# Two cross-attention blocks, a ternary feed-forward and a gated feed-forward layer

A Trainium2 kernel in raw Bass, and a series of changes to it. Each change is traced through the code, then its result is given.

The kernel runs a first cross-attention, a ternary-weight feed-forward, a second cross-attention in loops over `B` and `PAIRS`, and a gated feed-forward on weights rounded from `w8`. Many matmul operands are split into a high and a low part: ScalarE writes the high part with an activation, and VectorE or GpSimd subtracts it from the source to get the low part. The second attention's weights pass through the two halves of `stage` as `NS` = 10 pieces (`wk`, `wv`, four parts of `wq`, four of `wo`), loaded by the sync engine and split under `split_hi` and `split_lo`; the same halves then carry the `w8` pieces. Every engine has its own program, and only counted semaphores order one engine against another.

## The inputs

The reference program's inputs, by name, type and shape:

~~~text
x: float32 [4, 256, 256]
ctx_1024: float32 [4, 256, 128]
mask_BxS2_bf1: bool [4, 256]
L0_xattn_Wq: float32 [128, 128]
L0_xattn_bq: float32 [128]
L0_xattn_Wk: float32 [128, 128]
L0_xattn_bk: float32 [128]
L0_ffn_w_norm: float32 [256]
L0_ffn_w_gv: float32 [2048, 256]
L0_ffn_w_out: float32 [256, 1024]
L1_xattn_Wq: float32 [256, 2048]
L1_xattn_Wk: float32 [128, 1024]
L1_xattn_Wv: float32 [128, 1024]
L1_xattn_Wo: float32 [2048, 256]
L1_ffn_gate_w: float32 [256, 768]
L1_ffn_up_w: float32 [256, 768]
L1_ffn_down_w: float32 [768, 256]
L1_ffn_gate_scale: float32 [768]
L1_ffn_up_scale: float32 [768]
L1_ffn_down_scale: float32 [256]
~~~

## The kernel

This version passes the check below. Parts that the changes do not touch are left out, as marked.

~~~python
from contextlib import ExitStack
import concourse.bass as bass
from concourse import mybir
P = 128
F32 = mybir.dt.float32
F32R = mybir.dt.float32r
BF16 = mybir.dt.bfloat16
I32 = mybir.dt.int32
U8 = mybir.dt.uint8
ALU = mybir.AluOpType
ACT = mybir.ActivationFunctionType
AX = mybir.AxisListType
EPS = 1e-5
ROUND = 1.5 * 2.0**23
MASKED = 1e30
FP8_STEP = 1.5 * 2.0**20
FP8_LEAST = 2.0**-6
FP8_OVER = 3.4028e38 / 460.0
def xattn_ffn_kernel(nc, x, ctxT, mask, wq0T, bq, wk0T, bk, w_norm, wgvT, woutT, wq, wk, wv, wo,
                     w8, gate_scale, up_scale, down_scale, out):
    T, D = x.shape
    C = ctxT.shape[0]
    B, S = mask.shape
    NT = T // P
    TB = NT // B
    KD = D // P
    SC = S // P
    HID = woutT.shape[0]
    KH = HID // P
    HEADS = wq.shape[1] // P
    PAIRS = wk.shape[1] // P
    INNER = gate_scale.shape[1] * P
    KI = INNER // P
    TOK = TB * P
    HALF = T // 2
    TH = HALF // P
    RING = 2
    CHUNK = 1024
    EIGHTS = PAIRS // 2
    PIECE = w8.shape[1] // (B * EIGHTS)
    SCALE = float(P) ** -0.5
# ... lines 42 to 47 left out
    with ExitStack() as ctx:
        def sem(name):
            return ctx.enter_context(nc.semaphore(name))
        def tile(stack, name, shape, dt=F32):
            return stack.enter_context(nc.sbuf_tensor(name, shape, dt))
# ... lines 53 to 157 left out
        pb = ctx.enter_context(nc.psum_tensor("pb", [P, 8, 512], F32))
        def bank(n):
            return pb[:, n, :]
        def bank16(n):
            return pb[:, n, :].bitcast(BF16)
        ld_w0, ld_wn, ld_mask, ld_scales = sem("ld_w0"), sem("ld_wn"), sem("ld_mask"), sem("ld_scales")
        ld_x = [sem(f"ld_x{b}") for b in range(B)]
        ld_wraw = [sem(f"ld_wraw{n}") for n in range(6)]
        ld_stage = [sem(f"ld_stage{n}") for n in range(2)]
        ld_eight = [sem(f"ld_eight{n}") for n in range(2)]
        stored = sem("stored")
        ident_zero, ident_done = sem("ident_zero"), sem("ident_done")
        filled = sem("filled")
        split_hi, split_lo = sem("split_hi"), sem("split_lo")
        w0hi_done, w0lo_done = sem("w0hi_done"), sem("w0lo_done")
        ld_ctx, ctx_hi_done, ctx_lo_done = [sem(f"ld_ctx{n}") for n in range(2)], sem("ctx_hi_done"), sem("ctx_lo_done")
        bn_done, mv_done = sem("bn_done"), sem("mv_done")
        ve1_done, ve2_done, ve3_done = sem("ve1_done"), sem("ve2_done"), sem("ve3_done")
        rstd1_done, rstd2_done, rstd3_done = sem("rstd1_done"), sem("rstd2_done"), sem("rstd3_done")
        qk_ps, qk_hi_done, qk_lo_done = sem("qk_ps"), sem("qk_hi_done"), sem("qk_lo_done")
        xn_done, xnT_ps, xnT_hi_done, xnT_lo_done = sem("xn_done"), sem("xnT_ps"), sem("xnT_hi_done"), sem("xnT_lo_done")
        e_ps, emax_done, exp1_done = sem("e_ps"), sem("emax_done"), sem("exp1_done")
        erec_done, norm1_done = sem("erec_done"), sem("norm1_done")
        aT_ps, aT_hi_done, aT_lo_done = sem("aT_ps"), sem("aT_hi_done"), sem("aT_lo_done")
        x1_ps, x1_done = sem("x1_ps"), sem("x1_done")
        wabs_done, wpart_done, wsum_ps, wmean_done = sem("wabs_done"), sem("wpart_done"), sem("wsum_ps"), sem("wmean_done")
        tern_sum, tern_clip, wgv8_done = sem("tern_sum"), sem("tern_clip"), sem("wgv8_done")
# ... lines 185 to 205 left out
        x4T_ps, x4T_hi_done, x4T_lo_done = sem("x4T_ps"), sem("x4T_hi_done"), sem("x4T_lo_done")
        g4_ps, u4_ps, silu4_done, fuse_done = sem("g4_ps"), sem("u4_ps"), sem("silu4_done"), sem("fuse_done")
        f_hi_done, f_lo_done, down_ps, dsc_done, y_done = sem("f_hi_done"), sem("f_lo_done"), sem("down_ps"), sem("dsc_done"), sem("y_done")
        WQ_PARTS = [(k, n) for n in range(HEADS * P // CHUNK) for k in range(KD)]
        SPLITS = [(wk, wk_hi[:], wk_lo[:]), (wv, wv_hi[:], wv_lo[:])]
        SPLITS += [(wq_v[:, k, n * CHUNK:(n + 1) * CHUNK], wq_hi[:, k, n * CHUNK:(n + 1) * CHUNK],
                    wq_lo[:, k, n * CHUNK:(n + 1) * CHUNK]) for k, n in WQ_PARTS]
        EARLY_SPLITS = len(SPLITS)
        HPC = CHUNK // D
        SPLITS += [(wo_v[:, h:h + HPC, :], wo_hi[:, h:h + HPC, :], wo_lo[:, h:h + HPC, :])
                   for h in range(0, HEADS, HPC)]
        NS = len(SPLITS)
        ABS_PARTS = 6
        ctx_raw = xb[:].rearrange("p t d -> p (t d)")[:, 0:B * S]
        CTX = B * S // 2
        def ctx_part(n):
            return slice(n * CTX, (n + 1) * CTX)
        def tiles(b):
            return slice(TB * b, TB * (b + 1))
        def kv_slot(i, k_tile, v_tile):
            if i % 2 == 0:
                return k_tile[:, (i // 2 + 1) % RING, :]
            return v_tile[:, ((i + 1) // 2) % RING, :, :].rearrange("p c n -> p (c n)")
        FREE8 = 2
        FREE = 1
        def staged(n):
            return stage[:, n % 2, :]
        def landed(eng, n):
            eng.wait_ge(ld_stage[n % 2], 16 * (n // 2 + 1))
        def as_f32(ap):
            return ap.bitcast(F32)
        block = ctx.enter_context(nc.Block())
        @block.sync
        def _(sp):
            for n in range(2):
                sp.dma_start(ctx_raw[:, ctx_part(n)], ctxT[:, ctx_part(n)]).then_inc(ld_ctx[n], 16)
            for b in range(B):
                sp.dma_start(xa[:, tiles(b), :], x_v[:, tiles(b), :]).then_inc(ld_x[b], 16)
            for n in range(4):
                sp.dma_start(wraw[:, n, :], wgv_v[:, n // 2, (n % 2) * CHUNK:(n % 2 + 1) * CHUNK]).then_inc(ld_wraw[n], 16)
            for n in range(2):
                sp.dma_start(wraw[:, 4 + n, :].rearrange("p (k n) -> p k n", n=D), wout_v[:, 4 * n:4 * n + 4, :]).then_inc(ld_wraw[4 + n], 16)
            sp.dma_start(wn[:], w_norm.rearrange("(a d) -> a d", a=1).broadcast_to([P, D])).then_inc(ld_wn, 16)
            sp.dma_start(dsc4[:], down_scale.rearrange("(a d) -> a d", a=1).broadcast_to([P, D])).then_inc(ld_scales, 16)
            for dst, src in ((gsc4, gate_scale), (usc4, up_scale)):
                sp.dma_start(dst[:], src).then_inc(ld_scales, 16)
            for n in range(NS):
                if n >= 2:
                    sp.wait_ge(split_hi, n - 1)
                    sp.wait_ge(split_lo, n - 1)
                dst = staged(n)
                if n >= EARLY_SPLITS:
                    dst = dst.rearrange("p (h d) -> p h d", d=D)
                sp.dma_start(dst, SPLITS[n][0]).then_inc(ld_stage[n % 2], 16)
            sp.wait_ge(split_hi, NS)
            sp.wait_ge(split_lo, NS)
            with sp.Fori(0, B) as b:
                for q in range(EIGHTS):
                    sp.wait_ge(sum8_done, b * EIGHTS + q + 1)
                    sp.dma_start(stage[:, q % 2, 0:PIECE], w8[:, bass.ds((b * EIGHTS + q) * PIECE, PIECE)]).then_inc(ld_eight[q % 2], 16)
            with sp.Fori(0, 2) as h:
                sp.wait_ge(y_done, (h + 1) * 2 + FREE)
                sp.dma_start(out_v[:, bass.ts(h, TH), :], xb[:, bass.ts(h, TH), :]).then_inc(stored, 16)
            sp.wait_ge(stored, 32)
        @block.gpsimd
        def _(pool):
            g = nc.gpsimd
            g.dma_start(mask_all[:, 0:B, 0:S], mask.rearrange("(a b) s -> a b s", a=1).broadcast_to([P, B, S])).then_inc(ld_mask, 16)
            g.memset(identf[:], 0.0).then_inc(ident_zero, 1)
            g.memset(nhalf[:], -0.5).then_inc(filled, 1)
            pool.wait_ge(ident_zero, 1)
            g.affine_select(out=identf[:], in_=identf[:], compare_op=ALU.not_equal, fill=1.0, base=0,
                            pattern=[[-1, P]], channel_multiplier=1).then_inc(ident_done, 1)
            pool.wait_ge(ident_done, 1)
            g.tensor_copy(identb[:], identf[:]).then_inc(ident_done, 1)
            def split(n):
                pool.wait_ge(split_hi, n + 1)
                raw, lo, hi = staged(n), SPLITS[n][2], SPLITS[n][1]
                if n >= EARLY_SPLITS:
                    raw = raw.rearrange("p (h d) -> p h d", d=D)
                g.tensor_tensor(lo, raw, as_f32(hi), ALU.subtract).then_inc(split_lo, 1)
            def power(planes, b, ve_done, rstd_done):
                pool.wait_ge(ve_done, b + 1)
                g.tensor_tensor(rstd[:, planes, tiles(b)], ve[:, planes, tiles(b)], nhalf[:, planes, tiles(b)], ALU.pow).then_inc(rstd_done, 1)
                pool.wait_ge(rstd_done, b + 1)
            def rows(dst, src, b, done):
                for t in range(TB):
                    tt = TB * b + t
                    g.tensor_scalar(dst[:, t, :], src[:, tt, :], nmean[:, tt:tt + 1], rstd[:, 0, tt:tt + 1],
                                    ALU.add, ALU.mult).then_inc(done, 1)
            def rows1(b):
                power(slice(0, 1), b, ve1_done, rstd1_done)
                if b >= 2:
                    pool.wait_ge(xnT_ps, b - 1)
                rows(xn1[:, b % 2, :, :], xa, b, xn_done)
            def probs1(b):
                pool.wait_ge(erec_done, b + 1)
                for t in range(SC):
                    g.tensor_scalar(pr[:, b % 2, t, :], pr[:, b % 2, t, :], erec[:, b, t:t + 1], 1.0,
                                    ALU.mult, ALU.mult).then_inc(norm1_done, 1)
            def base(b):
                power(slice(0, 2), b, ve2_done, rstd2_done)
                rows(xb[:, tiles(b), :], xa, b, h0_done)
                pool.wait_ge(h0_done, TB * (b + 1))
                g.tensor_tensor(xb[:, tiles(b), :], xb[:, tiles(b), :], xa[:, tiles(b), :], ALU.add).then_inc(base_done, 1)
            def quantised(b):
                pool.wait_ge(hr_done, b + 1)
                g.tensor_scalar(hq[:, b, :, :], gbuf[:, b % 2, :, :], -ROUND, 1.0, ALU.add, ALU.mult).then_inc(hq_done, 1)
            def ternary_out(n):
                pool.wait_ge(tern_clip, 4 + n + 1)
                g.tensor_scalar(wout8[:, 4 * n:4 * n + 4, :].rearrange("p k n -> p (k n)"), wraw[:, 4 + n, :], -ROUND, 1.0,
                                ALU.add, ALU.mult).then_inc(wout8_done, 1)
            pool.wait_ge(filled, 4)
            rows1(0)
            rows1(1)
# ... lines 321 to 333 left out
            def integers(j):
                if j >= 2:
                    pool.wait_ge(uqT_ps, j - 1)
                pool.wait_ge(ur_done, j + 1)
                g.tensor_scalar(uq[:, j % 2, :], ur[:], -ROUND, 1.0, ALU.add, ALU.mult).then_inc(uq_done, 1)
            def rows3(b):
                power(slice(0, 1), b, ve3_done, rstd3_done)
                if b >= 1:
                    pool.wait_ge(xT_ps, b)
                rows(xn3, xb, b, xn3_done)
            for j in range(NT):
                if j in (1, 2):
                    base(j + 1)
                integers(j)
                if j >= 4 and j % TB == 0:
                    rows3(j // TB - 2)
                if j in (1, 2):
                    quantised(j + 1)
                split(j + 1)
            rows3(B - 2)
            split(NS - 1)
            rows3(B - 1)
            def slots(b, b4):
                g.tensor_copy(cs_hi[:], as_f32(ctx_hi[:, bass.ts(b, S)])).then_inc(slot_done, 1)
                g.tensor_copy(cs_lo[:], as_f32(ctx_lo[:, bass.ts(b, S)])).then_inc(slot_done, 1)
            pool.wait_ge(xT_lo_done, B)
            slots(0, 0)
            pool.wait_ge(mask_step, 4)
            g.tensor_copy(mask_now[:], mask_all[:, 0, :]).then_inc(maskslot_done, 1)
            def normalise(count):
                pool.wait_ge(srec_done, count)
                pool.sem_inc(pool_passed, 1)
                for k in range(2):
                    g.tensor_scalar(sm[:, k, :], sm[:, k, :], srec[:, k:k + 1], mask_now[:, S:S + 1],
                                    ALU.mult, ALU.mult).then_inc(norm_done, 1)
            normalise(1)
            with pool.Fori(0, B) as b:
                for i in range(PAIRS):
                    if i == PAIRS - 2:
                        pool.wait_ge(kv_ps, b * PAIRS + PAIRS)
                        slots(b + 1, 0)
                    if i == PAIRS - 1:
                        pool.wait_ge(sm_done, b * (4 * PAIRS) + 4 * PAIRS)
                        pool.wait_ge(norm_done, b * (2 * PAIRS) + 2 * PAIRS)
                        pool.wait_ge(norm_v_done, b * (2 * PAIRS) + 2 * PAIRS)
                        g.tensor_copy(mask_now[:], mask_all[:, b + 1, :]).then_inc(maskslot_done, 1)
                    normalise(b * (2 * PAIRS) + 2 * (i + 1) + 1)
                    n = b * EIGHTS + i // 2
                    if i % 2 == 0:
                        pool.wait_ge(step8_done, n + 1)
                        g.tensor_tensor(sum8, stage[:, i // 2 % 2, 0:PIECE], step8, ALU.add).then_inc(sum8_done, 1)
                        pool.wait_ge(sum8_done, n + 1 + FREE8)
                        g.tensor_tensor(sum8, sum8, step8, ALU.subtract).then_inc(near8_done, 1)
                    else:
                        pool.wait_ge(over8_done, n + 1)
                        g.tensor_tensor(w8r[:, bass.ds(n * PIECE, PIECE)], sum8, step8, ALU.add).then_inc(w8_done, 1)
            pool.wait_ge(ve3_done, B + 1)
            g.tensor_tensor(rstd[:, 0, :], ve[:, 0, :], nhalf[:, 0, :], ALU.pow).then_inc(rstd3_done, 1)
        @block.scalar
        def _(act):
            a = nc.scalar
            def split(n):
                landed(act, n)
                raw = staged(n)
                if n >= EARLY_SPLITS:
                    raw = raw.rearrange("p (h d) -> p h d", d=D)
                a.activation(SPLITS[n][1], raw, ACT.Copy).then_inc(split_hi, 1)
            for n, w in enumerate((wq0T, wk0T)):
                act.dma_start(w0[:, n, :], w).then_inc(ld_w0, 16)
            for n, v in enumerate((bq, bk)):
                act.dma_start(bqk[:, n:n + 1], v.rearrange("(p a) -> p a", a=1)).then_inc(ld_w0, 16)
            act.wait_ge(ld_w0, 64)
            a.activation(w0_hi[:], w0[:], ACT.Copy).then_inc(w0hi_done, 1)
            for n in range(2):
                act.wait_ge(ld_ctx[n], 16)
                a.activation(ctx_hi[:, ctx_part(n)], ctx_raw[:, ctx_part(n)], ACT.Copy).then_inc(ctx_hi_done, 1)
            def sums(n):
                act.wait_ge(ld_wraw[n], 16)
                if n >= 1:
                    act.wait_ge(wabs_done, n)
                a.activation(ur[:], wraw[:, n, :], ACT.Abs, accum_out=wabs[:, n:n + 1]).then_inc(wabs_done, 1)
            def projected1(b):
                act.wait_ge(qk_ps, b + 1)
                if b >= 2:
                    act.wait_ge(e_ps, b - 1)
                for n in range(2):
                    a.activation(qk_hi[:, b % 2, n * S:(n + 1) * S], bank(4 * (b % 2))[:, n * S:(n + 1) * S], ACT.Identity,
                                 bias=bqk[:, n:n + 1]).then_inc(qk_hi_done, 1)
            def rows1(b):
                act.wait_ge(xnT_ps, b + 1)
                if b >= 2:
                    act.wait_ge(x1_ps, b - 1)
                a.activation(xnT_hi[:, b % 2, :, :].rearrange("p k t -> p (k t)"), bank(4 * (b % 2) + 1), ACT.Copy).then_inc(xnT_hi_done, 1)
            def exps1(b):
                act.wait_ge(emax_done, b + 1)
                if b >= 2:
                    act.wait_ge(aT_ps, b - 1)
                for t in range(SC):
                    a.activation(pr[:, b % 2, t, :], bank(4 * (b % 2) + 2)[:, t * S:(t + 1) * S], ACT.Exp,
                                 bias=emax[:, b, t:t + 1], accum_out=esum[:, b, t:t + 1]).then_inc(exp1_done, 1)
            def probs1(b):
                act.wait_ge(aT_ps, b + 1)
                if b >= 1:
                    act.wait_ge(x1_ps, b)
                a.activation(aT_hi[:].rearrange("p k t -> p (k t)"), bank(4 * (b % 2) + 3), ACT.Copy).then_inc(aT_hi_done, 1)
            projected1(0)
            projected1(1)
# ... lines 441 to 456 left out
            exps1(3)
            rows1(3)
            def ternary(n):
                act.wait_ge(tern_clip, n + 1)
                a.activation(wgv8[:, n // 2, n % 2 * CHUNK:(n % 2 + 1) * CHUNK], wraw[:, n, :], ACT.Identity,
                             bias=minus_round[:]).then_inc(wgv8_done, 1)
            for n in range(2):
                ternary(n)
            probs1(3)
            for n in range(2, 4):
                ternary(n)
            split(0)
            for j in range(NT + 2):
                if j < NT:
                    act.wait_ge(gate_ps, j + 1)
                    if j >= 1:
                        act.wait_ge(u_done, j)
                    a.activation(sg[:], pb[:, 2:4, :].rearrange("p k n -> p (k n)"), ACT.Silu, scale=gsc[:, j:j + 1]).then_inc(silu_done, 1)
                if 1 <= j <= NT:
                    act.wait_ge(uqs_done, j)
                    if j >= 2:
                        act.wait_ge(uq_done, j - 1)
                    a.activation(ur[:], u[(j - 1) % 2], ACT.Identity, bias=plus_round[:], scale=uqs[:, j - 1:j]).then_inc(ur_done, 1)
                if j >= 2:
                    act.wait_ge(uqT_ps, j - 1)
                    if j >= 3:
                        act.wait_ge(ffn_ps, j - 2)
                    a.activation(uqT[:].rearrange("p k t -> p (k t)"), bank16(5), ACT.Copy).then_inc(uqT_done, 1)
                if j + 1 < NS:
                    split(j + 1)
                if j >= 5 and j % TB == 1:
                    b = (j - 5) // TB
                    act.wait_ge(xT_ps, b + 1)
                    a.activation(xT_hi[:, :, b * TOK:(b + 1) * TOK], bank(4).rearrange("p (k t) -> p k t", k=KD), ACT.Copy).then_inc(xT_hi_done, 1)
            act.wait_ge(xT_ps, B)
            a.activation(xT_hi[:, :, (B - 1) * TOK:B * TOK], bank(4).rearrange("p (k t) -> p k t", k=KD), ACT.Copy).then_inc(xT_hi_done, 1)
            def keys_or_values(count, i):
                act.wait_ge(kv_ps, count)
                a.activation(kv_slot(i, k_hi, v_hi), bank(7), ACT.Copy).then_inc(kv_hi_done, 1)
            def queries(count):
                act.wait_ge(q_ps, count)
                a.activation(q_hi[:], bank(0), ACT.Copy, scale=-SCALE).then_inc(q_hi_done, 1)
            def exps(done):
                for k in range(4):
                    act.wait_ge(sm_done, done + k + 1)
                    a.activation(sm[:, k, :], sm[:, k, :], ACT.Exp, bias=smin[:, k:k + 1], scale=-1.0,
                                 accum_out=ssum[:, k:k + 1]).then_inc(exp_done, 1)
# ... lines 504 to 507 left out
            with act.Fori(0, B) as b:
                for i in range(PAIRS):
                    queries(b * PAIRS + i + 2)
                    for c in range(SC):
                        act.wait_ge(pT_ps, b * (SC * PAIRS) + SC * i + c + 1)
                        a.activation(pT_hi[:, c, :], bank(3 + c), ACT.Copy).then_inc(pT_hi_done, 1)
                    keys_or_values(b * PAIRS + i + 3, i)
                    exps(b * (4 * PAIRS) + 4 * (i + 1))
                    act.wait_ge(oT_ps, b * PAIRS + i + 1)
                    a.activation(oT_hi[:, i % 2, :], bank(5), ACT.Copy).then_inc(oT_hi_done, 1)
            act.wait_ge(ld_scales, 48)
            with act.Fori(0, 2) as h:
                for k in range(KD):
                    act.wait_ge(x4T_ps, h * KD + k + 1)
                    a.activation(x4T_hi[:, k, :], bank(k), ACT.Copy).then_inc(x4T_hi_done, 1)
                for i in range(KI + 1):
                    if i < KI:
# ... lines 525 to 528 left out
                    if i >= 1:
                        act.wait_ge(fuse_done, h * KI + i)
                        a.activation(f_hi[:, (i - 1) % 2, :], fuse[:], ACT.Copy).then_inc(f_hi_done, 1)
        @block.vector
        def _(dve):
# ... lines 534 to 541 left out
            for t in (ctx_hi[:, B * S:], ctx_lo[:, B * S:]):
                v.memset(as_f32(t), 0.0).then_inc(filled, 1)
            for t in (xT_hi[:, :, B * TOK:], xT_lo[:, :, B * TOK:]):
                v.memset(as_f32(t), 0.0).then_inc(filled, 1)
            dve.wait_ge(w0hi_done, 1)
            v.tensor_tensor(w0_lo[:], w0[:], as_f32(w0_hi[:]), ALU.subtract).then_inc(w0lo_done, 1)
            for n in range(2):
                dve.wait_ge(ctx_hi_done, n + 1)
                v.tensor_tensor(ctx_lo[:, ctx_part(n)], ctx_raw[:, ctx_part(n)], as_f32(ctx_hi[:, ctx_part(n)]), ALU.subtract).then_inc(ctx_lo_done, 1)
            bn_count = [0]
            def stats(src, sl):
                for t in range(sl.start, sl.stop):
                    v.bn_stats(bnst[:, t, :], src[:, t, :]).then_inc(bn_done, 1)
                bn_count[0] += sl.stop - sl.start
                dve.wait_ge(bn_done, bn_count[0])
                for t in range(sl.start, sl.stop):
                    v.bn_aggr(mv[:, t, :], bnst[:, t, :]).then_inc(mv_done, 1)
                dve.wait_ge(mv_done, bn_count[0])
                v.tensor_scalar(nmean[:, sl], mv[:, sl, 0], -1.0, None, ALU.mult)
            def stats1(b):
                dve.wait_ge(ld_x[b], 16)
                stats(xa, tiles(b))
                v.tensor_scalar(ve[:, 0, tiles(b)], mv[:, tiles(b), 1], EPS, None, ALU.add).then_inc(ve1_done, 1)
            def qk_low(b):
                dve.wait_ge(qk_hi_done, 2 * (b + 1))
                for n in range(2):
                    cols = slice(n * S, (n + 1) * S)
                    v.scalar_tensor_tensor(qk_lo[:, b % 2, cols], bank(4 * (b % 2))[:, cols], bqk[:, n:n + 1],
                                           as_f32(qk_hi[:, b % 2, cols]), ALU.add, ALU.subtract).then_inc(qk_lo_done, 1)
            def rows1_low(b):
                dve.wait_ge(xnT_hi_done, b + 1)
                v.tensor_tensor(xnT_lo[:, b % 2, :, :].rearrange("p k t -> p (k t)"), bank(4 * (b % 2) + 1),
                                as_f32(xnT_hi[:, b % 2, :, :]).rearrange("p k t -> p (k t)"), ALU.subtract).then_inc(xnT_lo_done, 1)
            def maxima1(b):
                dve.wait_ge(e_ps, b + 1)
                v.tensor_reduce(emax[:, b, :], bank(4 * (b % 2) + 2).rearrange("p (t s) -> p t s", s=S), AX.X, ALU.max,
                                negate=True).then_inc(emax_done, 1)
            def inverse1(b):
                dve.wait_ge(exp1_done, SC * (b + 1))
                v.reciprocal(erec[:, b, :], esum[:, b, :]).then_inc(erec_done, 1)
            def probs1_low(b):
                dve.wait_ge(aT_hi_done, b + 1)
                if b >= 1:
                    dve.wait_ge(x1_ps, b)
                v.tensor_tensor(aT_lo[:].rearrange("p k t -> p (k t)"), bank(4 * (b % 2) + 3),
                                as_f32(aT_hi[:]).rearrange("p k t -> p (k t)"), ALU.subtract).then_inc(aT_lo_done, 1)
            def added1(b):
                dve.wait_ge(x1_ps, b + 1)
                sl = tiles(b)
                v.tensor_tensor(xa[:, sl, :].rearrange("p t d -> p (t d)"), bank(4 * (b % 2) + 3), xa[:, sl, :].rearrange("p t d -> p (t d)"),
                                ALU.add).then_inc(x1_done, 1)
            def weight_means():
                dve.wait_ge(wsum_ps, 1)
                for n, count in enumerate((D * 2 * HID, HID * D)):
                    v.tensor_scalar(wmean[:, n:n + 1], bank(5)[:, n:n + 1], 1.0 / count, EPS, ALU.mult, ALU.max).then_inc(wmean_done, 1)
                dve.wait_ge(wmean_done, 2)
                v.reciprocal(wscale[:], wmean[:]).then_inc(wmean_done, 1)
                dve.wait_ge(wmean_done, 3)
            def ternary(n):
                w = wraw[:, n, :]
                which = n // 4
                v.tensor_scalar(w, w, wscale[:, which:which + 1], ROUND, ALU.mult, ALU.add).then_inc(tern_sum, 1)
                dve.wait_ge(tern_sum, n + 1)
                v.tensor_scalar(w, w, ROUND + 1.0, ROUND - 1.0, ALU.min, ALU.max).then_inc(tern_clip, 1)
            def centred(b):
                sl = tiles(b)
                dve.wait_ge(x1_done, b + 1)
                stats(xa, sl)
                v.tensor_scalar(ve[:, 0, sl], mv[:, sl, 1], EPS, None, ALU.add)
                v.tensor_scalar(ve[:, 1, sl], mv[:, sl, 1], 1.0 + EPS, EPS * EPS, ALU.mult, ALU.add).then_inc(ve2_done, 1)
                if b == 0:
                    dve.wait_ge(ld_wn, 16)
                if b >= 2:
                    dve.wait_ge(hq_done, b - 1)
                for t in range(TB):
                    tt = TB * b + t
                    v.scalar_tensor_tensor(gbuf[:, b % 2, t, :], xa[:, tt, :], mv[:, tt, 0:1], wn[:], ALU.subtract, ALU.mult).then_inc(g_done, 1)
                dve.wait_ge(g_done, TB * (b + 1))
                v.tensor_reduce(hmax[:, sl], gbuf[:, b % 2, :, :], AX.X, ALU.max, apply_absolute_value=True).then_inc(gmax_done, 1)
            h_count = [0]
            def h_next(ins):
                h_count[0] += 1
                ins.then_inc(h_step, 1)
                dve.wait_ge(h_step, h_count[0])
# ... lines 626 to 637 left out
            def transposed(b):
                v.tensor_scalar(gsc[:, tiles(b)], hstep[:, tiles(b)], wmean[:, 0:1], None, ALU.mult)
                dve.wait_ge(hqT_ps, b + 1)
                if b >= 2:
                    dve.wait_ge(value_ps, TB * (b - 1))
                v.tensor_copy(hqT[:, b % 2, :, :].rearrange("p k t -> p (k t)"), bank16(1 if b == 0 else 7)[:, 0:KD * TOK]).then_inc(hqT_done, 1)
            u_count = [0]
            def u_next(ins):
                u_count[0] += 1
                ins.then_inc(u_step, 1)
                dve.wait_ge(u_step, u_count[0])
            def hidden(j):
                dve.wait_ge(silu_done, j + 1)
                dve.wait_ge(value_ps, j + 1)
                if j >= 2:
                    dve.wait_ge(ur_done, j - 1)
                v.tensor_tensor(u[j % 2], pb[:, 0:2, :].rearrange("p k n -> p (k n)"), sg[:], ALU.mult).then_inc(u_done, 1)
                dve.wait_ge(u_done, j + 1)
                one = slice(j, j + 1)
                u_next(v.tensor_reduce(umax[:, one], u[j % 2], AX.X, ALU.max, apply_absolute_value=True))
                u_next(v.tensor_scalar(ucl[:, one], umax[:, one], gsc[:, one], EPS, ALU.mult, ALU.max))
                u_next(v.reciprocal(urec[:, one], ucl[:, one]))
                v.tensor_scalar(uqs[:, one], urec[:, one], gsc[:, one], 127.0, ALU.mult, ALU.mult).then_inc(uqs_done, 1)
                v.tensor_scalar(osc[:, one], ucl[:, one], 1.0 / 127.0, wmean[:, 1:2], ALU.mult, ALU.mult).then_inc(osc_done, 1)
            def second(j):
                dve.wait_ge(ffn_ps, j + 1)
                dve.wait_ge(osc_done, j + 1)
                dve.wait_ge(base_done, j // TB + 1)
                v.scalar_tensor_tensor(xb[:, j, :], bank(6)[:, 0:D], osc[:, j:j + 1], xb[:, j, :], ALU.mult, ALU.add).then_inc(x2_done, 1)
            def third_stats(b):
                dve.wait_ge(x2_done, TB * (b + 1))
                stats(xb, tiles(b))
                v.tensor_scalar(ve[:, 0, tiles(b)], mv[:, tiles(b), 1], EPS, None, ALU.add).then_inc(ve3_done, 1)
            def third_low(b):
                dve.wait_ge(xT_hi_done, b + 1)
                cols = slice(b * TOK, (b + 1) * TOK)
                v.tensor_tensor(xT_lo[:, :, cols], bank(4).rearrange("p (k t) -> p k t", k=KD), as_f32(xT_hi[:, :, cols]),
                                ALU.subtract).then_inc(xT_lo_done, 1)
            stats1(0)
            stats1(1)
            qk_low(0)
            qk_low(1)
            maxima1(0)
            maxima1(1)
            rows1_low(0)
            inverse1(0)
            rows1_low(1)
            inverse1(1)
            stats1(2)
            probs1_low(0)
            qk_low(2)
# ... lines 689 to 699 left out
            dve.wait_ge(wabs_done, ABS_PARTS)
            v.tensor_reduce(wpart[:, 0:1], wabs[:, 0:4], AX.X, ALU.add).then_inc(wpart_done, 1)
            v.tensor_reduce(wpart[:, 1:2], wabs[:, 4:6], AX.X, ALU.add).then_inc(wpart_done, 1)
            added1(2)
            scaled(0)
# ... lines 705 to 719 left out
            for j in range(1, NT + 2):
                if j < NT:
                    hidden(j)
                if j >= 2:
                    second(j - 2)
                if j % TB == 1 and j + 1 < NT:
                    transposed(j // TB + 1)
                if 2 <= j <= 3:
                    scaled(j)
                if j <= 2:
                    centred(j + 1)
                if j >= 3 and j % TB == 1:
                    third_stats((j - 3) // TB)
                if j >= 5 and j % TB == 1:
                    third_low((j - 5) // TB)
            third_low(B - 1)
            dve.wait_ge(ld_mask, 16)
            v.tensor_reduce(mask_all[:, 0:B, S], mask_all[:, 0:B, 0:S], AX.X, ALU.max).then_inc(mask_step, 1)
            dve.wait_ge(mask_step, 1)
            v.tensor_scalar(mask_all[:, 0:B, 0:S], mask_all[:, 0:B, 0:S], -MASKED, MASKED, ALU.mult, ALU.add).then_inc(mask_step, 1)
            v.memset(mask_all[:, B, :], 0.0).then_inc(mask_step, 2)
            def q_low(count):
                dve.wait_ge(q_hi_done, count)
                v.scalar_tensor_tensor(q_lo[:], bank(0), -SCALE, as_f32(q_hi[:]), ALU.mult, ALU.subtract).then_inc(q_lo_done, 1)
            def kv_low(count, i):
                dve.wait_ge(kv_hi_done, count)
                v.tensor_tensor(kv_slot(i, k_lo, v_lo), bank(7), as_f32(kv_slot(i, k_hi, v_hi)), ALU.subtract).then_inc(kv_lo_done, 1)
            def masked(heads_done, mask_count):
                for k in range(4):
                    if k == 0:
                        dve.wait_ge(maskslot_done, mask_count)
                    if k % 2 == 0:
                        dve.wait_ge(s_ps, heads_done + k // 2 + 1)
# ... lines 753 to 756 left out
            def normalise(exps_before, sums_inverted):
                for h in range(2):
                    two = slice(2 * h, 2 * h + 2)
                    dve.wait_ge(exp_done, exps_before + 2 * (h + 1))
                    v.reciprocal(srec[:, two], ssum[:, two]).then_inc(srec_done, 1)
                dve.wait_ge(srec_done, sums_inverted)
                for k in (2, 3):
                    v.tensor_scalar(sm[:, k, :], sm[:, k, :], srec[:, k:k + 1], mask_now[:, S:S + 1],
                                    ALU.mult, ALU.mult).then_inc(norm_v_done, 1)
            kv_low(1, -2)
            q_low(1)
# ... lines 768 to 770 left out
            with dve.Fori(0, B) as b:
                for i in range(PAIRS):
                    q_low(b * PAIRS + i + 2)
                    for c in range(SC):
                        dve.wait_ge(pT_hi_done, b * (SC * PAIRS) + SC * i + c + 1)
                        v.tensor_tensor(pT_lo[:, c, :], bank(3 + c), as_f32(pT_hi[:, c, :]), ALU.subtract).then_inc(pT_lo_done, 1)
                    kv_low(b * PAIRS + i + 3, i)
                    masked(b * (2 * PAIRS) + 2 * (i + 1), b + (2 if i == PAIRS - 1 else 1))
                    normalise(b * (4 * PAIRS) + 4 * (i + 1), b * (2 * PAIRS) + 2 * (i + 2))
                    dve.wait_ge(oT_hi_done, b * PAIRS + i + 1)
                    v.tensor_tensor(oT_lo[:, i % 2, :], bank(5), as_f32(oT_hi[:, i % 2, :]), ALU.subtract).then_inc(oT_lo_done, 1)
                    n = b * EIGHTS + i // 2
                    if i % 2 == 0:
# ... lines 784 to 787 left out
                        dve.wait_ge(exp8_done, n + 1)
                        v.tensor_scalar(step8, step8, FP8_LEAST, FP8_STEP, ALU.max, ALU.mult).then_inc(step8_done, 1)
                    else:
                        dve.wait_ge(near8_done, n + 1)
                        v.tensor_scalar(step8, sum8, FP8_OVER, 0.0, ALU.mult, ALU.mult).then_inc(over8_done, 1)
                dve.wait_ge(attn_ps, b + 1)
                rows = xb[:, bass.ts(b, TB), :]
                v.tensor_tensor(rows, bank(6).rearrange("p (t d) -> p t d", d=D), rows, ALU.add).then_inc(x3_done, 1)
            dve.wait_ge(x3_done, B + FREE)
            stats(xb, slice(0, NT))
            v.tensor_scalar(ve[:, 0, :], mv[:, :, 1], EPS, None, ALU.add).then_inc(ve3_done, 1)
            dve.wait_ge(rstd3_done, B + 1)
            dve.wait_ge(ld_scales, 48)
# ... lines 801 to 826 left out
        def _(pe):
# ... lines 828 to 838 left out
            def project1(b):
                cols = slice(b * S, (b + 1) * S)
                if b >= 2:
                    pe.wait_ge(qk_lo_done, 2 * (b - 1))
                    pe.wait_ge(ctx_lo_done, 2)
                for n in range(2):
                    last = product(bank(4 * (b % 2))[:, n * S:(n + 1) * S],
                                   [(w0_hi[:, n, :], w0_lo[:, n, :], ctx_hi[:, cols], ctx_lo[:, cols])])
                last.then_inc(qk_ps, 1)
            def rows1(b):
                pe.wait_ge(xn_done, TB * (b + 1))
                if b >= 2:
                    pe.wait_ge(xnT_lo_done, b - 1)
                for k in range(KD):
                    for t in range(TB):
                        last = t_.transpose(bank(4 * (b % 2) + 1)[:, k * TOK + t * P:k * TOK + (t + 1) * P],
                                            xn1[:, b % 2, t, k * P:(k + 1) * P], identf[:])
                last.then_inc(xnT_ps, 1)
# ... lines 857 to 866 left out
            def probs(b):
                pe.wait_ge(norm1_done, SC * (b + 1))
                if b >= 2:
                    pe.wait_ge(x1_done, b - 1)
                for k in range(SC):
                    for t in range(SC):
                        last = t_.transpose(bank(4 * (b % 2) + 3)[:, k * S + t * P:k * S + (t + 1) * P],
                                            pr[:, b % 2, t, k * P:(k + 1) * P], identf[:])
                last.then_inc(aT_ps, 1)
# ... lines 876 to 913 left out
            def hidden(j):
                pe.wait_ge(uq_done, j + 1)
                if j >= 1:
                    pe.wait_ge(uqT_done, j)
                for k in range(KH):
                    last = t_.transpose(bank16(5)[:, k * P:(k + 1) * P], uq[:, j % 2, k * P:(k + 1) * P], identb[:])
                last.then_inc(uqT_ps, 1)
# ... lines 921 to 929 left out
            def rows3(b):
                pe.wait_ge(xn3_done, TB * (b + 1))
                if b >= 1:
                    pe.wait_ge(xT_lo_done, b)
                for k in range(KD):
                    for t in range(TB):
                        last = t_.transpose(bank(4)[:, k * TOK + t * P:k * TOK + (t + 1) * P],
                                            xn3[:, t, k * P:(k + 1) * P], identf[:])
                last.then_inc(xT_ps, 1)
# ... lines 939 to 979 left out
            rows3(B - 1)
            def keys_values(i, free, slots):
                pe.wait_ge(slot_done, slots)
                if free is not None:
                    pe.wait_ge(kv_lo_done, free)
                    pe.wait_ge(kv_hi_done, free)
                if i % 2 == 0:
                    for n in range(2):
                        pair = (i + 2 + n) % PAIRS
                        cols = slice(pair * P, (pair + 1) * P)
                        last = product(bank(7)[:, n * S:(n + 1) * S], [(wk_hi[:, cols], wk_lo[:, cols], cs_hi[:], cs_lo[:])])
                else:
                    pair = (i + 1) % PAIRS
                    cols = slice(pair * P, (pair + 2) * P)
                    for c in range(SC):
                        rows = slice(c * P, (c + 1) * P)
                        last = product(bank(7)[:, c * 2 * P:(c + 1) * 2 * P],
                                       [(cs_hi[:, rows], cs_lo[:, rows], wv_hi[:, cols], wv_lo[:, cols])])
                last.then_inc(kv_ps, 1)
            def queries(i, b, free):
                if free is not None:
# ... lines 1001 to 1008 left out
            def scores(i, q_count, free):
# ... lines 1010 to 1014 left out
                for h in range(2):
# ... lines 1016 to 1019 left out
                    last.then_inc(s_ps, 1)
            def attn_out(i, count):
                pe.wait_ge(oT_hi_done, count)
                pe.wait_ge(oT_lo_done, count + FREE)
                for h in range(2):
                    for t in range(TB):
                        rows = slice(h * TOK + t * P, h * TOK + (t + 1) * P)
                        head = 2 * i + h
                        last = product(bank(6)[:, t * D:(t + 1) * D],
                                       [(oT_hi[:, i % 2, rows], oT_lo[:, i % 2, rows], wo_hi[:, head, :], wo_lo[:, head, :])],
                                       start=head == 0 and t == 0, stop=head == HEADS - 1, check=True)
                return last
            pe.wait_ge(split_lo, NS)
            pe.wait_ge(filled, 8)
            keys_values(-2, None, 2)
            pe.wait_ge(x2_done, NT)
            queries(0, 0, None)
            keys_values(-1, 1, 2)
            scores(0, 1, None)
            with pe.Fori(0, B) as b:
                for i in range(PAIRS):
                    g0 = b * PAIRS + i
                    queries((i + 1) % PAIRS, b + (i + 1) // PAIRS, g0 + 1)
                    for c in range(SC):
                        if c == 0:
# ... lines 1045 to 1100 left out
_ORDER = ["x", "ctxT", "mask", "wq0T", "bq", "wk0T", "bk", "w_norm", "wgvT", "woutT", "wq", "wk", "wv", "wo",
          "w8", "gate_scale", "up_scale", "down_scale"]
def kernel(**inputs):
# ... lines 1104 to 1107 left out
    def arr(name):
        return np.asarray(inputs[name])
    def rows_of(w):
        return w.reshape(-1, 128, w.shape[1]).transpose(1, 0, 2).reshape(128, -1)
# ... lines 1112 to 1128 left out
    for name in _ORDER:
        a = np.ascontiguousarray(host[name])
        arrays[f"in_{name}"] = a
        args.append(nc.dram_tensor(f"in_{name}", a.shape, mb.dt.from_np(a.dtype), kind="ExternalInput").ap())
    out = nc.dram_tensor("out", arrays["in_x"].shape, mb.dt.float32, kind="ExternalOutput").ap()
# ... lines 1134 to 1137 left out
~~~

## The check

Each version is built for the chip and then run in the instruction-level simulator with its race detector on. The run must end, and the outputs must be finite and agree with the reference within bounds. A version can fail by a data race (a PSUM bank conflict among them), a semaphore race, a deadlock, NaN or inf, wrong values, a read of memory that it has not written, or a refusal by the build. The simulator fills memory that was never written with NaN and refuses most reads of bytes that still belong to an earlier tile.

## Change 1, to the kernel above

~~~diff
--- before.py
+++ after.py
@@ -349,17 +349,14 @@
                     rows3(j // TB - 2)
                 if j in (1, 2):
                     quantised(j + 1)
-                split(j + 1)
+                if j + 1 < NS - 2:
+                    split(j + 1)
             rows3(B - 2)
-            split(NS - 1)
             rows3(B - 1)
-            def slots(b, b4):
+            def slots(b):
                 g.tensor_copy(cs_hi[:], as_f32(ctx_hi[:, bass.ts(b, S)])).then_inc(slot_done, 1)
                 g.tensor_copy(cs_lo[:], as_f32(ctx_lo[:, bass.ts(b, S)])).then_inc(slot_done, 1)
-            pool.wait_ge(xT_lo_done, B)
-            slots(0, 0)
             pool.wait_ge(mask_step, 4)
-            g.tensor_copy(mask_now[:], mask_all[:, 0, :]).then_inc(maskslot_done, 1)
             def normalise(count):
                 pool.wait_ge(srec_done, count)
                 pool.sem_inc(pool_passed, 1)
@@ -371,7 +368,7 @@
                 for i in range(PAIRS):
                     if i == PAIRS - 2:
                         pool.wait_ge(kv_ps, b * PAIRS + PAIRS)
-                        slots(b + 1, 0)
+                        slots(b + 1)
                     if i == PAIRS - 1:
                         pool.wait_ge(sm_done, b * (4 * PAIRS) + 4 * PAIRS)
                         pool.wait_ge(norm_done, b * (2 * PAIRS) + 2 * PAIRS)
@@ -673,6 +670,15 @@
                 cols = slice(b * TOK, (b + 1) * TOK)
                 v.tensor_tensor(xT_lo[:, :, cols], bank(4).rearrange("p (k t) -> p k t", k=KD), as_f32(xT_hi[:, :, cols]),
                                 ALU.subtract).then_inc(xT_lo_done, 1)
+            def mask_values():
+                dve.wait_ge(ld_mask, 16)
+                v.tensor_reduce(mask_all[:, 0:B, S], mask_all[:, 0:B, 0:S], AX.X, ALU.max).then_inc(mask_step, 1)
+                dve.wait_ge(mask_step, 1)
+                v.tensor_scalar(mask_all[:, 0:B, 0:S], mask_all[:, 0:B, 0:S], -MASKED, MASKED, ALU.mult, ALU.add).then_inc(mask_step, 1)
+                v.memset(mask_all[:, B, :], 0.0).then_inc(mask_step, 2)
+            def split_low(n):
+                dve.wait_ge(split_hi, n + 1)
+                v.tensor_tensor(SPLITS[n][2], staged(n).rearrange("p (h d) -> p h d", d=D), as_f32(SPLITS[n][1]), ALU.subtract).then_inc(split_lo, 1)
             stats1(0)
             stats1(1)
             qk_low(0)
@@ -730,14 +736,17 @@
                     centred(j + 1)
                 if j >= 3 and j % TB == 1:
                     third_stats((j - 3) // TB)
+                if j == 5:
+                    mask_values()
                 if j >= 5 and j % TB == 1:
                     third_low((j - 5) // TB)
+                if j >= NT - 1 and j <= NT:
+                    split_low(NS - 2 + j - (NT - 1))
             third_low(B - 1)
-            dve.wait_ge(ld_mask, 16)
-            v.tensor_reduce(mask_all[:, 0:B, S], mask_all[:, 0:B, 0:S], AX.X, ALU.max).then_inc(mask_step, 1)
-            dve.wait_ge(mask_step, 1)
-            v.tensor_scalar(mask_all[:, 0:B, 0:S], mask_all[:, 0:B, 0:S], -MASKED, MASKED, ALU.mult, ALU.add).then_inc(mask_step, 1)
-            v.memset(mask_all[:, B, :], 0.0).then_inc(mask_step, 2)
+            v.tensor_copy(cs_hi[:], as_f32(ctx_hi[:, 0:S])).then_inc(slot_done, 1)
+            v.tensor_copy(cs_lo[:], as_f32(ctx_lo[:, 0:S])).then_inc(slot_done, 1)
+            dve.wait_ge(mask_step, 4)
+            v.tensor_copy(mask_now[:], mask_all[:, 0, :]).then_inc(maskslot_done, 1)
             def q_low(count):
                 dve.wait_ge(q_hi_done, count)
                 v.scalar_tensor_tensor(q_lo[:], bank(0), -SCALE, as_f32(q_hi[:]), ALU.mult, ALU.subtract).then_inc(q_lo_done, 1)
~~~

The change moves the last two low splits and the first `cs_hi`, `cs_lo` and `mask_now` copies to VectorE, and runs VectorE's mask computation earlier. Two things are to be checked: whether each `split_lo` count still identifies which splits are finished when both GpSimd and VectorE raise it, and whether VectorE's first slot copies are ordered against every other access of `cs_hi`, `cs_lo` and `mask_now`.

The sync engine issues load n after `sp.wait_ge(split_lo, n - 1)`, because load n overwrites the half of `stage` that held piece n - 2. For n = 9 it waits for 8, meaning that piece 7 has been read. GpSimd now handles pieces up to 7, and VectorE's `split_low` handles 8 and 9; both end in `.then_inc(split_lo, 1)`.

VectorE's `split_low(8)` itself waits only for `split_hi` at 9. ScalarE's piece 8 gives that once load 8 has landed, and load 8 was released by `split_lo` at 7, which is pieces 0 to 6. GpSimd's `split(7)` is no part of this chain, and the `third_low(1)` in front of `split_low(8)` reaches back no further than GpSimd's `rows3(1)`, which stands before `split(7)`. So with GpSimd at 7, VectorE can finish piece 8 and bring the count to 8. Load 9 then overwrites half 1 while GpSimd still has piece 7 to read. The count no longer identifies a piece: a semaphore race.

The slot copies do hold. They raise `slot_done` to 2, `keys_values(-2, None, 2)` waits for 2, and GpSimd's `slots(b + 1)` follows `kv_ps` at 8; the `mask_now` copy follows `mask_step` at 4.

Verdict: it fails with a semaphore race.

Result: the version failed with a semaphore race.

~~~text
SemaphoreRace: SP (I-93) waits for semaphore $123 split_lo >= 8, which can be met by Pool (I-296) (incremented it to 8) and also by DVE (I-1427) (incremented it to 9): on hardware the wait may pass after either.
~~~

## Change 2, to the kernel above

~~~diff
--- before.py
+++ after.py
@@ -169,6 +169,7 @@
         ident_zero, ident_done = sem("ident_zero"), sem("ident_done")
         filled = sem("filled")
         split_hi, split_lo = sem("split_hi"), sem("split_lo")
+        split_lo_v = sem("split_lo_v")
         w0hi_done, w0lo_done = sem("w0hi_done"), sem("w0lo_done")
         ld_ctx, ctx_hi_done, ctx_lo_done = [sem(f"ld_ctx{n}") for n in range(2)], sem("ctx_hi_done"), sem("ctx_lo_done")
         bn_done, mv_done = sem("bn_done"), sem("mv_done")
@@ -215,6 +216,7 @@
         SPLITS += [(wo_v[:, h:h + HPC, :], wo_hi[:, h:h + HPC, :], wo_lo[:, h:h + HPC, :])
                    for h in range(0, HEADS, HPC)]
         NS = len(SPLITS)
+        LAST = 2
         ABS_PARTS = 6
         ctx_raw = xb[:].rearrange("p t d -> p (t d)")[:, 0:B * S]
         CTX = B * S // 2
@@ -258,7 +260,8 @@
                     dst = dst.rearrange("p (h d) -> p h d", d=D)
                 sp.dma_start(dst, SPLITS[n][0]).then_inc(ld_stage[n % 2], 16)
             sp.wait_ge(split_hi, NS)
-            sp.wait_ge(split_lo, NS)
+            sp.wait_ge(split_lo, NS - LAST)
+            sp.wait_ge(split_lo_v, LAST)
             with sp.Fori(0, B) as b:
                 for q in range(EIGHTS):
                     sp.wait_ge(sum8_done, b * EIGHTS + q + 1)
@@ -349,17 +352,14 @@
                     rows3(j // TB - 2)
                 if j in (1, 2):
                     quantised(j + 1)
-                split(j + 1)
+                if j + 1 < NS - LAST:
+                    split(j + 1)
             rows3(B - 2)
-            split(NS - 1)
             rows3(B - 1)
-            def slots(b, b4):
+            def slots(b):
                 g.tensor_copy(cs_hi[:], as_f32(ctx_hi[:, bass.ts(b, S)])).then_inc(slot_done, 1)
                 g.tensor_copy(cs_lo[:], as_f32(ctx_lo[:, bass.ts(b, S)])).then_inc(slot_done, 1)
-            pool.wait_ge(xT_lo_done, B)
-            slots(0, 0)
             pool.wait_ge(mask_step, 4)
-            g.tensor_copy(mask_now[:], mask_all[:, 0, :]).then_inc(maskslot_done, 1)
             def normalise(count):
                 pool.wait_ge(srec_done, count)
                 pool.sem_inc(pool_passed, 1)
@@ -371,7 +371,7 @@
                 for i in range(PAIRS):
                     if i == PAIRS - 2:
                         pool.wait_ge(kv_ps, b * PAIRS + PAIRS)
-                        slots(b + 1, 0)
+                        slots(b + 1)
                     if i == PAIRS - 1:
                         pool.wait_ge(sm_done, b * (4 * PAIRS) + 4 * PAIRS)
                         pool.wait_ge(norm_done, b * (2 * PAIRS) + 2 * PAIRS)
@@ -673,6 +673,15 @@
                 cols = slice(b * TOK, (b + 1) * TOK)
                 v.tensor_tensor(xT_lo[:, :, cols], bank(4).rearrange("p (k t) -> p k t", k=KD), as_f32(xT_hi[:, :, cols]),
                                 ALU.subtract).then_inc(xT_lo_done, 1)
+            def mask_values():
+                dve.wait_ge(ld_mask, 16)
+                v.tensor_reduce(mask_all[:, 0:B, S], mask_all[:, 0:B, 0:S], AX.X, ALU.max).then_inc(mask_step, 1)
+                dve.wait_ge(mask_step, 1)
+                v.tensor_scalar(mask_all[:, 0:B, 0:S], mask_all[:, 0:B, 0:S], -MASKED, MASKED, ALU.mult, ALU.add).then_inc(mask_step, 1)
+                v.memset(mask_all[:, B, :], 0.0).then_inc(mask_step, 2)
+            def split_low(n):
+                dve.wait_ge(split_hi, n + 1)
+                v.tensor_tensor(SPLITS[n][2], staged(n).rearrange("p (h d) -> p h d", d=D), as_f32(SPLITS[n][1]), ALU.subtract).then_inc(split_lo_v, 1)
             stats1(0)
             stats1(1)
             qk_low(0)
@@ -730,14 +739,17 @@
                     centred(j + 1)
                 if j >= 3 and j % TB == 1:
                     third_stats((j - 3) // TB)
+                if j == 5:
+                    mask_values()
                 if j >= 5 and j % TB == 1:
                     third_low((j - 5) // TB)
+                if j >= NT - 1 and j <= NT:
+                    split_low(NS - LAST + j - (NT - 1))
             third_low(B - 1)
-            dve.wait_ge(ld_mask, 16)
-            v.tensor_reduce(mask_all[:, 0:B, S], mask_all[:, 0:B, 0:S], AX.X, ALU.max).then_inc(mask_step, 1)
-            dve.wait_ge(mask_step, 1)
-            v.tensor_scalar(mask_all[:, 0:B, 0:S], mask_all[:, 0:B, 0:S], -MASKED, MASKED, ALU.mult, ALU.add).then_inc(mask_step, 1)
-            v.memset(mask_all[:, B, :], 0.0).then_inc(mask_step, 2)
+            v.tensor_copy(cs_hi[:], as_f32(ctx_hi[:, 0:S])).then_inc(slot_done, 1)
+            v.tensor_copy(cs_lo[:], as_f32(ctx_lo[:, 0:S])).then_inc(slot_done, 1)
+            dve.wait_ge(mask_step, 4)
+            v.tensor_copy(mask_now[:], mask_all[:, 0, :]).then_inc(maskslot_done, 1)
             def q_low(count):
                 dve.wait_ge(q_hi_done, count)
                 v.scalar_tensor_tensor(q_lo[:], bank(0), -SCALE, as_f32(q_hi[:]), ALU.mult, ALU.subtract).then_inc(q_lo_done, 1)
@@ -1029,7 +1041,8 @@
                                        [(oT_hi[:, i % 2, rows], oT_lo[:, i % 2, rows], wo_hi[:, head, :], wo_lo[:, head, :])],
                                        start=head == 0 and t == 0, stop=head == HEADS - 1, check=True)
                 return last
-            pe.wait_ge(split_lo, NS)
+            pe.wait_ge(split_lo_v, LAST)
+            pe.wait_ge(split_lo, NS - LAST)
             pe.wait_ge(filled, 8)
             keys_values(-2, None, 2)
             pe.wait_ge(x2_done, NT)
~~~

The change moves the last `LAST` low splits to VectorE under their own semaphore `split_lo_v`, with the first slot and mask copies, and adjusts the sync and TensorE waits. Two things are to be checked: whether the waits on `split_lo` and `split_lo_v` cover every `stage` reuse and weight read, and whether the first `cs_hi`, `cs_lo` and `mask_now` copies are ordered after their sources without GpSimd's `xT_lo_done` wait.

GpSimd's `if j + 1 < NS - LAST:` ends its pieces at 7, so it alone raises `split_lo`, to 8. VectorE runs `split_low(8)` at j = 7 and `split_low(9)` at j = 8, raising `split_lo_v` to 2. The sync engine's load n waits for `split_lo` at n - 1; the largest, 8 for load 9, still means that piece 7 was read. Before the `w8` loads it waits for 8 and for 2, which covers all ten low reads. TensorE takes the same two waits before `keys_values(-2, None, 2)`, so all low weights are written, and each followed its `split_hi`.

VectorE waited for `ctx_hi_done` at 2 before writing the second half of `ctx_lo`. Its `qk_low(2)` then waits for `qk_hi_done` at 6, which needs `qk_ps` at 3, and TensorE's `project1(2)` waits for `ctx_lo_done` at 2. Both sources are complete before the copies. In VectorE's program they also come after `third_low(B - 1)`.

`mask_values` raises `mask_step` by 1, 1 and 2, and the `mask_now` copy waits for 4. GpSimd's `normalise(1)` reads `mask_now` after `srec_done` at 1, whose reciprocal follows VectorE's `masked` and its wait on `maskslot_done`. TensorE reads the slots after `slot_done` at 2, and GpSimd rewrites them after `kv_ps` at 8.

Verdict: it passes the check.

Result: the version passed the check.

## Change 3, on top of change 2

~~~diff
--- before.py
+++ after.py
@@ -681,7 +681,7 @@
                 v.memset(mask_all[:, B, :], 0.0).then_inc(mask_step, 2)
             def split_low(n):
                 dve.wait_ge(split_hi, n + 1)
-                v.tensor_tensor(SPLITS[n][2], staged(n).rearrange("p (h d) -> p h d", d=D), as_f32(SPLITS[n][1]), ALU.subtract).then_inc(split_lo_v, 1)
+                v.tensor_tensor(SPLITS[n][2], staged(n).rearrange("p (h d) -> p h d", d=D), as_f32(SPLITS[n][1]), ALU.subtract).then_inc(split_lo, 1)
             stats1(0)
             stats1(1)
             qk_low(0)
~~~

The change makes VectorE's `split_low` increment `split_lo` in place of `split_lo_v`, leaving all waits as they are. Two things are to be checked: whether `split_lo_v` still reaches `LAST` for the sync engine and TensorE, and whether `split_lo`, raised by both GpSimd and VectorE, still tells its waiters which splits have finished.

In the version it starts from, `split_low` held the only increment of `split_lo_v`, a name which that version introduced. With the increment moved, `split_lo_v` stays at 0 while `sp.wait_ge(split_lo_v, LAST)` and `pe.wait_ge(split_lo_v, LAST)` ask for 2. Neither can pass, which is one fault. The sync engine, however, meets the other first, in `for n in range(NS):`, which precedes its final waits.

There load 9 waits for `split_lo` at `n - 1` = 8, to know that piece 7 has left half 1 of `stage`. GpSimd raises `split_lo` for pieces up to 7, and VectorE now raises it for 8 and 9. VectorE's `split_low(8)` waits for `split_hi` at 9, which needs load 8, and load 8 needs `split_lo` at 7, that is pieces 0 to 6. The `third_low(1)` in front of it reaches back no further than GpSimd's `rows3(1)`, which stands before `split(7)`.

GpSimd's `split(7)` and VectorE's `split_low(8)` are therefore unordered. If VectorE is first, the eighth increment is for piece 8, and load 9 overwrites piece 7 while GpSimd is still to read it. The wait can be met by either engine: a semaphore race that could also corrupt `wo_lo` on a chip.

Verdict: it fails with a semaphore race.

Result: the version failed with a semaphore race.

~~~text
SemaphoreRace: SP (I-93) waits for semaphore $123 split_lo >= 8, which can be met by Pool (I-297) (incremented it to 8) and also by DVE (I-1428) (incremented it to 9): on hardware the wait may pass after either.
~~~
